# A change to a kernel

A Trainium2 kernel in raw Bass. Each change is traced through the code before it is run; then its result is given, and at the end why.

## The inputs

The reference program's inputs, by name, type and shape:

~~~text
L0_attn_x: float32 [2, 1024, 256]
L0_attn_W_K: float32 [16, 128, 256]
L0_attn_W_Q: float32 [16, 128, 256]
L0_attn_W_V: float32 [16, 128, 256]
L0_attn_W_O: float32 [256, 2048]
L0_ffn_router_weight: float32 [32, 256]
L0_ffn_e_score_correction_bias: float32 [32]
L0_ffn_gate_proj: float32 [32, 128, 256]
L0_ffn_up_proj: float32 [32, 128, 256]
L0_ffn_down_proj: float32 [32, 256, 128]
L0_ffn_shared_gate: float32 [256, 256]
L0_ffn_shared_up: float32 [256, 256]
L0_ffn_shared_down: float32 [256, 256]
~~~

## The kernel

This version passes the check below. Parts that the changes do not touch are left out, as marked.

~~~python
import concourse.bass as bass
import numpy as np
from concourse import mybir
from contextlib import ExitStack
F32 = mybir.dt.float32
F32R = mybir.dt.float32r
BF16 = mybir.dt.bfloat16
ALU = mybir.AluOpType
ACT = mybir.ActivationFunctionType
AX = mybir.AxisListType
P = 128
B, S, D = 2, 1024, 256
H, DH = 16, 128
E, I, SI = 32, 128, 256
G, TOPG, TOPK = 8, 4, 8
SCALE = 2.5
EPS = 1e-5
MASKED = -1.0e30
NEVER = -3.0e38
ND = D // P
NT = S // P
NQ = 512
NC = S // NQ
BC = NQ // P
PAIRS = H // 2
EX = E + SI // I
PAIR = """
# ... lines 28 to 33 left out
START = """
# ... lines 35 to 37 left out
MIDDLE = """
# ... lines 39 to 44 left out
ROUTE = """
# ... lines 46 to 51 left out
LAST = """
# ... lines 53 to 57 left out
def items(order):
    return [(w[0], *(int(i) for i in w[1:].split(".")), *([0] * ("." not in w))) for w in order.split()]
PROJ = [(1, "q", 0), (1, "k", 0), (1, "q", 1), (1, "k", 1),
        (0, "q", 0), (0, "k", 0), (0, "q", 1), (0, "k", 1)] + [(None, "v", n) for n in range(NT // 2)]
NX = len(PROJ)
X_OWN = 4
ROWS = 2 * NT
TRS = 2 * (BC + NT)
BANKED = TRS + 2 * 2 * NC
NP = B * PAIRS
STATS, APPLY = 2 * BC + 1, BC + 4
TILES = 96
PT = TILES // 2
WORD = 16
BIG = 16384.0
RING, WC = 8, 6 * D
WH = WC // 2
GU = 2 * ND * I
PRE = 4
NS = B * NT
NTASK = NS + B * PT
TASKS = [("s", 0, NT), ("m", 0, PT), ("m", 1, PT), ("s", 1, NT)]
TAIL = 36
COMBINE = NT + PT + 6
YQ, GATHERS, FLYING = 4, 32, 4
def task(g):
    for what, b, n in TASKS:
        if g < n:
            return what, b, g
        g -= n
def is_rows(g):
    return NT <= g < NT + B * PT
def step_items(n):
    result = [("A", n + 2, 0)] * (n + 2 < NTASK) + [("C", n, 0)]
    return result + [("E", n + 4, 0)] * is_rows(n + 4) + [("B", n + 1, 0)] * (n + 1 < NTASK)
def after_attention():
    extra = items("N3.0 Y2.1 N3.1 N3.2 N3.3 Y3.0 Y3.1 L1.0 L1.1 M1")
    extra += [("G", 1, n) for n in range(10)] + [("K", 1, 0), ("Q", 1, 0)]
    extra += [("K", 1, n) for n in range(1, 7)] + [("J", 1, 0), ("Z", 1, 0)]
    extra += [("K", 1, n) for n in range(7, 19)]
    result = [extra.pop(0), ("B", 0, 0)]
    for n in range(TAIL):
        step = step_items(n)
        for at in (1, 3) if n < 12 else (2,):
            if extra:
                step.insert(at, extra.pop(0))
        result += step
    assert not extra
    return result
def tail_items():
    result, late = [], [("F", 1, i) for i in range(NT * TOPK)]
    for n in range(TAIL, NTASK):
        result += step_items(n)
        if n >= COMBINE and 2 * (n - COMBINE) < NT * TOPK:
            result += [("F", 0, 2 * (n - COMBINE)), ("F", 0, 2 * (n - COMBINE) + 1)]
        if n >= NT + B * PT:
            result += late[:8]
            del late[:8]
    return result + late
def woven(order, extra):
    result = list(order)
    for n, item in reversed(list(enumerate(extra))):
        result.insert((n + 1) * len(order) // (len(extra) + 1), item)
    return result
START, PAIR, MIDDLE = items(START), items(PAIR), items(MIDDLE)
ROUTE, LAST = items(ROUTE), items(LAST) + after_attention()
SLOTS = woven(PAIR, [("G", 0, n) for n in range(10)] + [("K", 0, 0), ("Q", 0, 0)])
DISPATCH = woven(PAIR, [("K", 0, n) for n in range(1, 19)])
def flat(t):
    return t[:, :, :].rearrange("p a b -> p (a b)")
def walk(order):
    count = {"TW": 0, "V": 0, "XYLMQJZ": 0}
    for kind, k, n in order:
        group = next((g for g in count if kind in g), None)
        yield kind, k, n, count.get(group)
        if group:
            count[group] += 1
def count_of(order, what):
    return next(m for *item, m in walk(order) if tuple(item) == what)
def t_count(k, n):
    return [0, BC, BC + NT, 2 * BC + NT][k] + n
def uses(order):
    return sum(kind in "XYLMQJZ" for kind, _, _ in order)
def runs():
    result, x_before = [], uses(START)
    for first, end, order in [(0, PAIRS - 1, PAIR), (PAIRS - 1, PAIRS, MIDDLE), (PAIRS, PAIRS + 1, ROUTE),
                              (PAIRS + 1, PAIRS + 2, SLOTS), (PAIRS + 2, PAIRS + 3, DISPATCH),
                              (PAIRS + 3, NP - 1, PAIR),
                              (NP - 1, NP, LAST)]:
        result.append((first, end, order, x_before))
        x_before += (end - first) * uses(order)
    return result
RUNS = runs()
X_ROUTE, X_SLOTS, X_LAST = RUNS[2][3], RUNS[3][3], RUNS[-1][3]
def each_pair(engine, pair, unroll_from=NP):
    for first, end, order, x_before in RUNS:
        b = first // PAIRS
        if end - first == 1 or first >= unroll_from:
            for p in range(first, end):
                pair(b, p, order, (p - first) * NX + x_before)
        else:
            with engine.Fori(first, end) as p:
                pair(b, p, order, (p - first) * NX + x_before)
def norm_of(order, half):
    return half + B * NC if order in (ROUTE, LAST) else half
def gathered(i):
    return i % NT, i // NT
def scored(k):
    return ((k + 1) // 2) % 2, (k + 1) % 2, k == 3
def width(r):
    return P * (r + 1)
def layer(nc, x, w_a, w_b, w_o, router, bias, experts, out):
    with ExitStack() as ctx:
        build(nc, ctx, x, w_a, w_b, w_o, router, bias, experts, out)
def build(nc, ctx, x, w_a, w_b, w_o, router, bias, experts, out):
    def sb(name, shape, dt=F32, until=ctx):
        return until.enter_context(nc.sbuf_tensor(name, shape, dt))
    def sem(name):
        return ctx.enter_context(nc.semaphore("s_" + name))
    ws = nc.dram_tensor("ws", [EX, P, WC], F32, kind="Internal").ap()
    xs = [nc.dram_tensor(f"xs_{b}", [TILES * P, D], F32, kind="Internal").ap() for b in range(B)]
    ys = [nc.dram_tensor(f"ys_{b}", [TILES * P, D], F32, kind="Internal").ap() for b in range(B)]
# ... lines 180 to 184 left out
    zero, neg_half = sb("zero", [P, 1]), sb("neg_half", [P, 1])
    xn = sb("xn", [P, NT, D])
    stats, mv = sb("stats", [P, 2, BC, 6]), sb("mv", [P, 2, BC, 2])
    var, inv = sb("var", [P, 2, BC]), sb("inv", [P, 2, BC])
    tmp, tmp2, scale = sb("tmp", [P, 2, BC]), sb("tmp2", [P, 2, BC]), sb("scale", [P, 2, BC])
    raw_a, a_hi, a_lo = sb("raw_a", [P, 1024]), sb("a_hi", [P, 1024], F32R), sb("a_lo", [P, 1024], F32R)
    raw_b, b_hi, b_lo = sb("raw_b", [P, 512]), sb("b_hi", [P, 512], F32R), sb("b_lo", [P, 512], F32R)
    raw_o = sb("raw_o", [P, 2, D])
    o_hi = [sb(f"o_hi{a}", [P, D], F32R) for a in range(2)]
    o_lo = [sb(f"o_lo{a}", [P, D], F32R) for a in range(2)]
    pL_hi, pL_lo = sb("pL_hi", [P, 2 * P], F32R), sb("pL_lo", [P, 2 * P], F32R)
    z_hi, z_lo = sb("z_hi", [P, NQ], F32R), sb("z_lo", [P, NQ], F32R)
# ... lines 197 to 209 left out
    chosen, seen = sb("chosen", [P, NT, E], BF16), sb("seen", [P, NT + 1, E], BF16)
    slots = [sb(f"slots{b}", [P, NT, TOPK], mybir.dt.int32) for b in range(B)]
    ck = [sb(f"ck{b}", [P, NT, TOPK]) for b in range(B)]
    tiles, base, end = sb("tiles", [P, E]), sb("base", [P, E]), sb("end", [P, E])
    number_int = sb("number_int", [1, TILES], mybir.dt.int32)[:, :]
    number, owner = sb("number", [1, TILES]), sb("owner", [1, TILES])
    need = sb("need", [1, TOPK], mybir.dt.int32)
    owners = [sb(f"owners{b}", [1, TILES // WORD], mybir.dt.int32) for b in range(B)]
    bit, gain = sb("bit", [1, TILES]), sb("gain", [1, TILES])
    bits = sb("bits", [1, TILES // WORD])
    ends = [sb(f"ends{b}", [1, E], mybir.dt.int32) for b in range(B)]
    expT_b1, counts_b1 = raw_a[0:E, :], raw_b[:, 0:(NT + 1) * E]
    worst_by, worst = raw_b[0:NT * TOPK, 288:288 + P], raw_b[0:NT * TOPK, 416:417]
    worst_row, worst_of = raw_b[0:1, 424:424 + NT * TOPK], raw_b[0:1, 488:488 + TOPK]
    with ExitStack() as attention:
        prob = [sb(f"prob{c}", [P, BC, NQ * (c + 1)], F32, attention) for c in range(NC)]
# ... lines 226 to 228 left out
        raw = [sb(f"raw{n}", [P, WH], F32, attention) for n in range(2)]
        v_hi = [sb(f"v_hi{a}", [P, NT, DH], F32R, attention) for a in range(2)]
        v_lo = [sb(f"v_lo{a}", [P, NT, DH], F32R, attention) for a in range(2)]
        v_raw = sb("v_raw", [P, NT, DH], F32, attention)
        q_hi = [sb(f"q_hi{a}", [P, S], F32R, attention) for a in range(2)]
        q_lo = [sb(f"q_lo{a}", [P, S], F32R, attention) for a in range(2)]
        k_hi = [sb(f"k_hi{a}", [P, S], F32R, attention) for a in range(2)]
        k_lo = [sb(f"k_lo{a}", [P, S], F32R, attention) for a in range(2)]
    with ExitStack() as routing:
        sb("below_split", [P, 6 * S + 6 * NQ], F32, routing)
        room_b0 = [sb(f"room{n}", [P, S], F32, routing) for n in range(3)]
        counts_b0 = sb("counts", [P, (NT + 1) * E], F32, routing)
        expT_b0 = sb("expT", [E, S], F32, routing)
    ring_cols = sb("ring", [P, RING * WC], F32R)
    ring = [ring_cols[:, n * WC:(n + 1) * WC] for n in range(RING)]
    later = sb("later", [P, 10 * D])
    with ExitStack() as routing:
        room_b1 = [sb(f"late_room{n}", [P, S], F32, routing) for n in range(3)]
    yg = [sb(f"yg{n}", [P, D])[:, :] for n in range(GATHERS // 2)]
    yg += [t[:, d, n * D:(n + 1) * D].bitcast(F32) for t in (xT_hi, xT_lo) for d in range(ND) for n in range(S // D)]
    xq = [sb(f"xq{n}", [P, 4, D])[:, :, :] for n in range(2)]
    xs_hi, xs_lo = [[t[:, n * NQ:(n + 1) * NQ] for n in range(2)] for t in (a_hi, a_lo)]
    sg, h = [[sb(f"{w}{n}", [P, 2 * I])[:, :] for n in range(2)] for w in ("sg", "h")]
    hT_hi, hT_lo = [[sb(f"hT_{w}{n}", [P, 2 * I], F32R)[:, :] for n in range(2)] for w in ("hi", "lo")]
    yq = [sb(f"yq{n}", [P, 4 * D])[:, :] for n in range(YQ)]
    rooms = [[r[:, :] for r in room_b0], [r[:, :] for r in room_b1]]
    rank_parts = [[rooms[b][1][:, n * NQ:(n + 1) * NQ].rearrange("p (t g h) -> p t g h", g=G, h=G)
                   for n in range(2)] for b in range(B)]
    expT, counts = [expT_b0[:, :], expT_b1], [counts_b0[:, :], counts_b1]
    thr_int = slots[0][:, 0, 0:NT]
    ps_s = [ctx.enter_context(nc.psum_tensor(f"ps_s{n}", [P, S], F32)) for n in range(2)]
    ps_t = [ctx.enter_context(nc.psum_tensor(f"ps_t{n}", [P, NQ], F32)) for n in range(2)]
    ps_z = ctx.enter_context(nc.psum_tensor("ps_z", [P, NQ], F32))
    ps_x = ctx.enter_context(nc.psum_tensor("ps_x", [P, NQ], F32))
    ps_gu = [ps_s[n][:, 0:NQ] for n in range(2)]
    ps_xT = [ps_s[n][:, NQ:] for n in range(2)]
    ps_hT = ps_t[0][:, 0:D]
    ps_y = [ps_t[1][:, :], ps_z[:, :]]
    s_const, s_load = sem("const"), [sem(f"load{n}") for n in range(B * NT // 2)]
    s_in, s_router = sem("in"), sem("router")
    s_raw_a, s_raw_b = sem("raw_a"), sem("raw_b")
    s_raw_o = [sem(f"raw_o{a}") for a in range(2)]
    s_stats, s_pow, s_apply = sem("stats"), sem("pow"), sem("apply")
    s_a, s_b, s_v1 = sem("split_a"), sem("split_b"), sem("split_v1")
    s_o = [sem(f"split_o{a}") for a in range(2)]
    s_pool = sem("pool_hi")
    s_scores, s_max, s_exp = sem("scores"), sem("max"), sem("exp")
    s_bank, s_hi, s_bank_free = sem("bank"), sem("pT_hi"), sem("bank_free")
    s_pv = sem("pv")
    s_x, s_x_hi, s_x_free = sem("x"), sem("x_hi"), sem("x_free")
    s_z_hi, s_z_lo = sem("z_hi"), sem("z_lo")
    s_inv = sem("inv_sum")
    s_route, s_seen, s_slots, s_tables = sem("route"), sem("seen"), sem("slots"), sem("tables")
    s_zeroed, s_xs = sem("zeroed"), [[sem("xs0")], [sem(f"xs1_{n}") for n in range(FLYING)]]
    s_raw, s_pre = [sem(f"raw{n}") for n in range(2)], sem("pre_split")
    s_ws = [sem(f"ws{n}") for n in range(2)]
    s_ring, s_w = [sem(f"ring{n}") for n in range(RING)], sem("weights")
    s_xq, s_xT, s_xs_hi, s_xs_lo = [sem(f"xq{n}") for n in range(2)], sem("xT"), sem("xs_hi"), sem("xs_lo")
    s_gu, s_silu, s_h = sem("gu"), sem("silu"), sem("h")
    s_hT, s_hT_hi, s_hT_lo = sem("hT"), sem("hT_hi"), sem("hT_lo")
    s_y, s_y_out, s_y_add = sem("y"), sem("y_out"), sem("y_add")
    s_ys = [sem(f"ys{n}") for n in range(YQ)]
    s_yg, s_acc = [sem(f"yg{n}") for n in range(GATHERS)], sem("acc")
    s_need = sem("need")
    s_out = [sem(f"out{b}") for b in range(B)]
    EXP0, BANK0, PV0, X0, O0 = 2, 2, 3, 1, 1
    WS0 = 16
    CONSTS = 25 + WORD
    X_SCORES = [X0 + x_before + count_of(order, ("M", b, 0)) + 1
                for b, (order, x_before) in enumerate([(ROUTE, X_ROUTE), (LAST, X_LAST)])]
    X_RANKS = [X0 + x_before + count_of(order, ("Q", b, 0)) + 1
               for b, (order, x_before) in enumerate([(SLOTS, X_SLOTS), (LAST, X_LAST)])]
    X_NEED = X0 + X_LAST + count_of(LAST, ("Z", 1, 0)) + 1
    X_TOKENS = X0 + X_LAST + count_of(LAST, ("Y", 2 * NC - 1, ND - 1)) + 1
    def y_done(b, t):
        return 2 * NT + b * TILES + t
    block = ctx.enter_context(nc.Block())
    @block.sync
    def _(sp):
# ... lines 308 to 318 left out
        def store_split(e, p, k, last):
            sp.wait_ge(s_pre, p * PRE + k + 1)
            sp.dma_start(ws[e], split_to[k % 2][:, :].bitcast(F32)).then_inc(s_ws[k % 2], 16)
            if not last:
                sp.dma_start(raw[k % 2][:, :], experts[e + 2]).then_inc(s_raw[k % 2], 16)
        def pair(p, now, then, count):
            sp.wait_ge(s_a, 2 * (p + 1))
            if then is not None:
                sp.dma_start(raw_a[:, :], w_a[then]).then_inc(s_raw_a, 16)
            if count:
                store_split(p * PRE, p, 0, False)
            sp.wait_ge(s_o[1], p + O0)
            sp.dma_start(raw_o[:, 1, :], w_o[now * 2 + 1]).then_inc(s_raw_o[1], 16)
            for k in range(1, 3) if count else ():
                store_split(p * PRE + k, p, k, False)
            sp.wait_ge(s_b, p + 1)
            if then is not None:
                sp.dma_start(raw_b[:, :], w_b[then]).then_inc(s_raw_b, 16)
            sp.wait_ge(s_o[0], p + 1)
            if then is not None:
                sp.dma_start(raw_o[:, 0, :], w_o[then * 2]).then_inc(s_raw_o[0], 16)
            for k in range(3, count):
                store_split(p * PRE + k, p, k, count > PRE and k >= count - 2)
            if count:
                for rows in (*xs, ys[1]):
                    to = rows.rearrange("(i t p) d -> i p t d", i=PAIRS, p=P)[now]
                    sp.dma_start(to, flat(taken).unsqueeze(1).to_broadcast([P, TILES // PAIRS, D]))\
                        .then_inc(s_zeroed, 16)
        with sp.Fori(0, PAIRS - 1) as i:
            pair(i, i, i + 1, PRE)
        pair(PAIRS - 1, PAIRS - 1, 0, PRE + 2)
        with sp.Fori(0, PAIRS - 1) as i:
            pair(PAIRS + i, i, i + 1, 0)
        pair(NP - 1, PAIRS - 1, None, 0)
        def relay(idx):
            sp.wait_ge(s_ring[(idx - 2) % RING], 16 * (idx // RING) + 16)
            sp.sem_inc(s_w, 1)
        def again(place):
            slot = (-1 - place) % RING
            loads = sum((idx - 2) % RING == slot for idx in range(2 + E))
            sp.wait_ge(s_ring[slot], 16 * (loads + place // RING))
            sp.sem_inc(s_w, 1)
        def load(slot, which):
            sp.dma_start(ring[slot].bitcast(F32), ws[which]).then_inc(s_ring[slot], 16)
        def until_done(b, e):
            until = sp.value_load(ends[b][0:1, e:e + 1], min_val=0, max_val=TILES)
            sp.wait_ge(s_y, until + y_done(b, 0))
        for idx in range(2 + E):
            if idx == 0:
# ... lines 368 to 371 left out
            elif RING <= idx < RING + 2:
                sp.wait_ge(s_y, y_done(0, 0))
            elif idx >= RING + 2:
                until_done(0, idx - 2 - RING)
# ... lines 376 to 391 left out
        for n in range(B * NT // 2):
            b, t = divmod(2 * n, NT)
            done = NT * TOPK - NT + t + 2
            sp.wait_ge(s_acc, b * NT * TOPK + done)
            sp.dma_start(out[b, t * P:(t + 2) * P, :].rearrange("(t p) d -> p t d", p=P),
                         acc[:, 2 * n:2 * n + 2, :]).then_inc(s_out[b], 16)
        for b in range(B):
            sp.wait_ge(s_out[b], 16 * NT // 2)
        for n in range(YQ):
            sp.wait_ge(s_ys[n], 16 * B * PT // 2 // YQ)
    @block.gpsimd
    def _(pool):
# ... lines 404 to 414 left out
        pool.sem_inc(s_o[1], O0)
        def split(hi, lo, src, count, done):
            pool.tensor_tensor(hi, src, zero[:, 0:1].to_broadcast([P, src.shape[-1]]),
                               ALU.add).then_inc(s_pool, 1)
            pool.wait_ge(s_pool, count + 1)
            pool.tensor_tensor(lo, src, hi.bitcast(F32), ALU.subtract).then_inc(done, 1)
        def power(q):
            pool.wait_ge(s_stats, (q + 1) * STATS)
            pool.tensor_tensor(inv[:, q % 2, :], var[:, q % 2, :],
                               neg_half[:, 0:1].to_broadcast([P, BC]), ALU.pow).then_inc(s_pow, 1)
        def split_a(count):
            for part in range(2):
                at = slice(part * 512, (part + 1) * 512)
                split(a_hi[:, at], a_lo[:, at], raw_a[:, at], count + part, s_a)
        power(0)
        power(1)
# ... lines 431 to 433 left out
        pool.wait_ge(s_raw_b, 16)
        split(b_hi[:, :], b_lo[:, :], raw_b[:, :], 2, s_b)
        pool.wait_ge(s_raw_o[0], 16)
        split(o_hi[0][:, :], o_lo[0][:, :], raw_o[:, 0, :], 3, s_o[0])
        pool.wait_ge(s_in, 32)
        split(flat(rw_hi), flat(rw_lo), flat(rw), 4, s_router)
# ... lines 440 to 461 left out
        pool.affine_select(out=earlier[:, :, :], in_=earlier[:, :, :], compare_op=ALU.is_gt, fill=0.0,
                           base=0, pattern=[[1, G], [-1, G]], channel_multiplier=0).then_inc(s_const, 1)
        def split_v1(p, count, x_before):
            pool.wait_ge(s_x_free, x_before + X0)
            pool.wait_ge(s_pv, PV0 + p * TRS)
            split(flat(v_hi[1]), flat(v_lo[1]), flat(v_raw), count, s_v1)
        def split_o1(p, count):
            pool.wait_ge(s_raw_o[1], 16 * p + 16)
            pool.wait_ge(s_bank, p * BANKED + 1)
            split(o_hi[1][:, :], o_lo[1][:, :], raw_o[:, 1, :], count, s_o[1])
        def pre_split(p, k, count):
            pool.wait_ge(s_raw[k % 2], 16 * (PRE // 2 * p + k // 2) + 16)
            pool.wait_ge(s_ws[k % 2], 16 * (PRE // 2 * p + k // 2) + WS0)
            split(split_to[k % 2][:, 0:WH], split_to[k % 2][:, WH:], raw[k % 2][:, :], count, s_pre)
        def scatter(b, i):
            t, k = divmod(i, TOPK)
            pool.indirect_dma_start(
                xs[b], bass.IndirectOffsetOnAxis(ap=slots[b][:, t, k:k + 1], axis=0),
                xn[:, t, :], None).then_inc(s_xs[b][i % len(s_xs[b])], 16)
        def paced_scatters(p, values, done):
            for n, v in enumerate(values):
                pool.wait_ge(s_pv, PV0 + p * TRS + v)
                scatter(0, (p - PAIRS - 3) * 16 + done + n)
        def pair(b, p, order, x_before):
            early = b == 0
            n = (6 + PRE) * p + 5 if early else 6 * p + 5 + PRE * PAIRS + 2
            if order is not LAST:
                pool.wait_ge(s_raw_a, 16 * p + 32)
                pool.wait_ge(s_x, x_before)
                split_a(n)
                n += 2
                if order is MIDDLE:
                    power(2)
                    power(3)
                elif order is ROUTE:
                    power(4)
                    power(5)
# ... lines 499 to 508 left out
            if order is LAST:
                return
            dispatching = not early and p >= PAIRS + 3
            if dispatching:
                if p == PAIRS + 3:
                    pool.wait_ge(s_slots, 1)
                    pool.wait_ge(s_zeroed, 16 * (B + 1) * PAIRS)
                paced_scatters(p, range(1, 4), 0)
            pool.wait_ge(s_raw_b, 16 * p + 32)
            pool.wait_ge(s_x, x_before + count_of(order, ("X", X_OWN - 1, 0)) + 1)
            split(b_hi[:, :], b_lo[:, :], raw_b[:, :], n, s_b)
            if dispatching:
                paced_scatters(p, range(5, 13), 3)
            pool.wait_ge(s_raw_o[0], 16 * p + 32)
            pool.wait_ge(s_pv, PV0 + p * TRS + t_count(2, 0) + 1)
            split(o_hi[0][:, :], o_lo[0][:, :], raw_o[:, 0, :], n + 1, s_o[0])
            n += 2
            if dispatching:
                paced_scatters(p, range(14, 19), 11)
            if early:
                for k in range(3, PRE + 2 * (order is MIDDLE)):
                    pre_split(p, k, n)
                    n += 1
        each_pair(pool, pair, PAIRS + 3)
        power(6)
        power(7)
        def gather(b, i):
            t, k = gathered(i)
            n = (b * NT * TOPK + i) % GATHERS
            pool.indirect_dma_start(
                yg[n], None, ys[b],
                bass.IndirectOffsetOnAxis(ap=slots[b][:, t, k:k + 1], axis=0)).then_inc(s_yg[n], 16)
        pool.wait_ge(s_slots, 2)
        for i in range(NT * TOPK):
            if i >= FLYING:
                pool.wait_ge(s_xs[1][i % FLYING], 16 * (i // FLYING))
            scatter(1, i)
        for n in range(YQ):
            pool.wait_ge(s_ys[n], 16 * PT // 2 // YQ)
        for i in range(NT * TOPK):
            if i >= GATHERS:
                pool.wait_ge(s_acc, i - GATHERS + 1)
            gather(0, i)
        pool.wait_ge(s_x_free, X_NEED)
        for k in range(TOPK):
            quad = pool.value_load(need[0:1, k:k + 1], min_val=0, max_val=TILES * P - 1) >> 9
            for n in range(YQ):
                pool.wait_ge(s_ys[n], (((quad + (YQ - n)) >> 2) + PT // 2 // YQ) * 16)
            pool.sem_inc(s_need, 1)
            for t in range(NT):
                i = k * NT + t
                pool.wait_ge(s_acc, NT * TOPK + i - GATHERS + 1)
                gather(1, i)
    @block.tensor
    def _(pe):
        pe.sem_inc(s_pv, PV0)
        pe.wait_ge(s_const, 8)
        def three(to, w_hi, w_lo, m_hi, m_lo, start, stop):
            pe.matmul(to, w_hi, m_hi, start=start, stop=False)
            pe.matmul(to, w_hi, m_lo, start=False, stop=False)
            return pe.matmul(to, w_lo, m_hi, start=False, stop=stop)
        def transpose_xn(q, d, bank):
            for t in range(BC):
                pe.wait_ge(s_apply, (q + 1) * APPLY - BC + t + 1)
                last = pe.transpose(bank[:, t * P:(t + 1) * P],
                                    xn[:, q % NC * BC + t, d * P:(d + 1) * P], ident[:, :])
            last.then_inc(s_x, 1)
        def project(b, n, bank, weights):
            a, what, part = PROJ[n]
            if a == 1:
                pe.wait_ge(s_b, weights)
                w_hi, w_lo = b_hi, b_lo
            else:
                pe.wait_ge(s_a, weights)
                w_hi, w_lo = a_hi, a_lo
            if what == "v":
                for j in range(2):
                    t = b * S + (2 * part + j) * P
                    for d in range(ND):
                        m = slice(512 + d * 2 * DH, 512 + (d + 1) * 2 * DH)
                        last = three(bank[:, j * 2 * DH:(j + 1) * 2 * DH],
                                     xT_hi[:, d, t:t + P], xT_lo[:, d, t:t + P],
                                     w_hi[:, m], w_lo[:, m], d == 0, d == ND - 1)
            else:
                at = 0 if what == "q" else ND * DH
                t = b * S + part * NQ
                for d in range(ND):
                    w = slice(at + d * DH, at + (d + 1) * DH)
                    last = three(bank[:, :], w_hi[:, w], w_lo[:, w], xT_hi[:, d, t:t + NQ],
                                 xT_lo[:, d, t:t + NQ], d == 0, d == ND - 1)
            last.then_inc(s_x, 1)
        def scores(a, r, row, x_need):
# ... lines 601 to 604 left out
            for k0 in range(0, width(r), NQ):
                k1 = max(min(width(r), k0 + NQ), k0 + 2 * P)
                diagonal = k0 <= r * P < k1
                last = three(to[:, k0:k1], q_hi[a][:, q], q_lo[a][:, q], k_hi[a][:, k0:k1],
# ... lines 609 to 613 left out
        def transpose(c, n, bank, use, rows):
            pe.wait_ge(s_bank_free, use + BANK0 - 1)
            pe.wait_ge(s_exp, rows + EXP0)
            for j in range(max(n - c * BC, 0), BC):
                last = pe.transpose(bank[:, j * P:(j + 1) * P], prob[c][:, j, n * P:(n + 1) * P],
                                    ident[:, :])
            last.then_inc(s_bank, 1)
        def times_v(a, c, n, t, t_use):
            pe.wait_ge(s_bank_free, t_use + BANK0 + 1)
            diag = max(n - c * BC, 0)
            if diag == BC - 1:
                m_hi, m_lo, q0 = pL_hi[:, :], pL_lo[:, :], (BC - 2) * P
            else:
                q0 = diag * P
                m_hi, m_lo = pT_hi[t % 3][:, q0:], pT_lo[t % 3][:, q0:]
            three(ps_z[:, q0:], v_hi[a][:, n, :], v_lo[a][:, n, :], m_hi, m_lo, n == 0,
                  n == (c + 1) * BC - 1).then_inc(s_pv, 1)
        def project_out(a, n, bank, use, chunk, weights):
            pe.wait_ge(s_bank_free, use + BANK0 - 1)
            pe.wait_ge(s_z_lo, chunk)
            pe.wait_ge(s_o[a], weights)
            for j in range(2):
                q = slice((2 * n + j) * P, (2 * n + j + 1) * P)
                last = three(bank[:, j * D:(j + 1) * D], z_hi[:, q], z_lo[:, q],
                             o_hi[a][:, :], o_lo[a][:, :], True, True)
            last.then_inc(s_bank, 1)
# ... lines 640 to 656 left out
        def logits(b, c, to):
            at = slice(b * S + c * NQ, b * S + (c + 1) * NQ)
            for d in range(ND):
                last = three(to[0:E, :], rw_hi[:, d, :], rw_lo[:, d, :], xT_hi[:, d, at],
                             xT_lo[:, d, at], d == 0, d == ND - 1)
            last.then_inc(s_x, 1)
        def transpose_scores(to, b):
            for t in range(NT):
                last = pe.transpose(to[:, t * E:(t + 1) * E], expT[b][:, t * P:(t + 1) * P],
                                    ident[0:E, 0:E])
            last.then_inc(s_x, 1)
        def count_ranks(b):
            pe.wait_ge(s_seen, b + 1)
            pe.matmul(ps_x[:, 0:NT * E], ones[:, :], seen[:, 0:NT, :].rearrange("p t e -> p (t e)"),
                      start=True, stop=False)
            pe.matmul(ps_x[:, 0:NT * E], tri[:, :], flat(chosen), start=False, stop=True)
            pe.matmul(ps_x[:, NT * E:(NT + 1) * E], ones[:, :], seen[:, NT, :],
                      start=True, stop=True).then_inc(s_x, 1)
        def turn(to, t, rows):
            pe.transpose(to, t, ident[0:rows, 0:rows]).then_inc(s_x, 1)
        weights, at_tile = {}, {}
        def expert(b, j):
            w, n = divmod(j, WORD)
            if n == 0:
                word = pe.value_load(owners[b][0:1, w:w + 1], min_val=0, max_val=2 ** (WORD + 4) - 1)
                at_tile["word"], at_tile["expert"] = word, pe.snap(word & (E - 1))
            else:
                at_tile["expert"] = pe.snap(at_tile["expert"] + (at_tile["growth"] & 1), min_val=0,
                                            max_val=E - 1)
            at_tile["growth"] = at_tile["word"] >> (5 + n)
            return at_tile["expert"]
        def gate_up(g):
            what, b, i = task(g)
            if g < 2:
                pe.wait_ge(s_exp, NP * ROWS + EXP0 - 1 + g)
            if what == "s":
                if i == 0:
                    pe.wait_ge(s_w, 2 if b == 0 else 2 + E + E - RING + 2)
                if i == 0 and b == 1:
                    pe.wait_ge(s_x_free, X_TOKENS)
                weights[g] = ring[RING - 2:] if b == 0 else [ring[RING - 1], ring[RING - 2]]
# ... lines 698 to 713 left out
                to = ps_gu[g % 2][:, j * 2 * I:(j + 1) * 2 * I].rearrange("p (m i) -> p m i", m=2)
                for d in range(ND):
                    last = three(to, *rows[j][d], hi[:, d], lo[:, d], d == 0, d == ND - 1)
            last.then_inc(s_gu, 1)
        def transpose_rows(g):
            _, b, i = task(g)
            u = g - NT
            if u % 2 == 0:
                pe.wait_ge(s_xq[u // 2 % 2], 16 * (u // 4) + 16)
            for j in range(2):
                for d in range(ND):
                    at = (j * ND + d) * P
                    last = pe.transpose(ps_xT[u % 2][:, at:at + P],
                                        xq[u // 2 % 2][:, u % 2 * 2 + j, d * P:(d + 1) * P], ident[:, :])
            last.then_inc(s_xT, 1)
        def transpose_h(g):
            if g == 0:
                pe.wait_ge(s_bank_free, BANK0 + NP * BANKED)
            pe.wait_ge(s_h, g + 1)
            for j in range(2):
                last = pe.transpose(ps_hT[:, j * I:(j + 1) * I], h[g % 2][:, j * I:(j + 1) * I], ident[:, :])
            last.then_inc(s_hT, 1)
        def down(g):
            what, _, _ = task(g)
            pe.wait_ge(s_hT_lo, g + 1)
            if g == 0:
                pe.wait_ge(s_bank_free, BANK0 + NP * BANKED)
            elif g == 1:
                pe.wait_ge(s_z_lo, NP * 4)
            for j in range(2):
                at = slice(j * I, (j + 1) * I)
                w = weights[g][j]
                hi, lo = w[:, GU:WH], w[:, WH + GU:]
                to = ps_y[g % 2][:, 0:D] if what == "s" else ps_y[g % 2][:, j * D:(j + 1) * D]
                last = three(to, hT_hi[g % 2][:, at], hT_lo[g % 2][:, at], hi, lo,
                             what == "m" or j == 0, what == "m" or j == 1)
                if what == "m":
                    last.then_inc(s_y, 1)
            if what == "s":
                last.then_inc(s_y, 2)
            del weights[g]
        def moe(kind, g):
            if kind == "A":
                gate_up(g)
            elif kind == "B":
                transpose_h(g)
            elif kind == "C":
                down(g)
            elif kind == "E":
                transpose_rows(g)
        for kind, k, n, m in walk(START):
            bank = [ps_x, ps_z][(m or 0) % 2]
            if kind in "XY" and m >= 2:
                pe.wait_ge(s_x_free, X0 + m - 1)
            if kind == "Y":
                transpose_xn(k, n, bank)
            elif kind == "X":
                half = 1 if PROJ[k][1] != "v" and PROJ[k][2] == 1 or k >= X_OWN + 6 else 0
                pe.wait_ge(s_x_free, X0 + count_of(START, ("Y", half, ND - 1)) + 1)
                project(0, k, bank, 1 if k < X_OWN + 4 else 2)
# ... lines 774 to 777 left out
        def pair(b, p, order, x_before):
            then = 1 if order is MIDDLE else b
            for kind, k, n, m in walk(order):
# ... lines 781 to 794 left out
                elif kind == "J":
                    pe.wait_ge(s_slots, k + 1)
                    turn(ps_x[0:NT * TOPK, 0:P], best[:, :, :].rearrange("p t k -> p (t k)"), P)
                elif kind == "Z":
                    turn(ps_x[0:1, 0:NT * TOPK], worst, NT * TOPK)
                elif kind in "ABCE":
                    moe(kind, k)
# ... lines 802 to 807 left out
    def _(act):
        act.dma_start(raw_a[:, :], w_a[0]).then_inc(s_raw_a, 16)
        act.dma_start(raw_b[:, :], w_b[0]).then_inc(s_raw_b, 16)
        act.dma_start(raw_o[:, 0, :], w_o[0]).then_inc(s_raw_o[0], 16)
        act.sem_inc(s_exp, EXP0)
        def xn_high(half, d, bank, use):
            act.wait_ge(s_x, use + 1)
            act.activation(xT_hi[:, d, half * NQ:(half + 1) * NQ], bank[:, :],
                           ACT.Copy).then_inc(s_x_hi, 1)
        def project(n, bank, use):
            a, what, part = PROJ[n]
            act.wait_ge(s_x, use + 1)
            if what == "v":
                src = bank[:, :].rearrange("p (t a h) -> p a t h", t=2, a=2)
                t = slice(2 * part, 2 * part + 2)
                act.activation(v_raw[:, t, :], src[:, 1], ACT.Copy)
                act.activation(v_hi[0][:, t, :], src[:, 0], ACT.Copy).then_inc(s_x_hi, 1)
            elif what == "q":
                act.activation(q_hi[a][:, part * NQ:(part + 1) * NQ], bank[:, :], ACT.Copy,
                               scale=DH ** -0.5).then_inc(s_x_hi, 1)
            else:
                act.activation(k_hi[a][:, part * NQ:(part + 1) * NQ], bank[:, :],
                               ACT.Copy).then_inc(s_x_hi, 1)
        def exponentials(r, row):
            act.wait_ge(s_max, row + 1)
            c, j = r // BC, r % BC
            act.activation(prob[c][:, j, 0:width(r)], ps_s[r % 2][:, 0:width(r)], ACT.Exp,
                           bias=neg_max[:, r:r + 1],
                           accum_out=row_sum[:, c, j:j + 1]).then_inc(s_exp, 1)
        def attend(kind, k, n, m, p):
            c = k % 2
            if kind == "R":
                na, c_, is_next = scored(k)
                r = c_ * BC + n
                exponentials(r, (p + 1) * ROWS + r if is_next else p * ROWS + na * NT + r)
            elif kind == "T":
                t = t_count(k, n)
                act.wait_ge(s_bank, p * BANKED + m + 1)
                act.wait_ge(s_pv, p * TRS + t + PV0 - 2)
                j = max(n - c * BC, 0)
                to = pL_hi[:, P:] if j == BC - 1 else pT_hi[t % 3][:, j * P:]
                act.activation(to, ps_t[m % 2][:, j * P:], ACT.Copy).then_inc(s_hi, 1)
            elif kind == "V" and n == (c + 1) * BC - 1:
                act.wait_ge(s_pv, p * TRS + m + PV0 + 1)
                act.activation(z_hi[:, :], ps_z[:, :], ACT.Copy).then_inc(s_z_hi, 1)
        def load_rows(q):
            b, i = divmod(q, PT // 2)
            if i == 0:
                for signal in s_xs[b]:
                    act.wait_ge(signal, 16 * NT * TOPK // len(s_xs[b]))
            act.dma_start(xq[q % 2], xs[b][i * NQ:(i + 1) * NQ, :].rearrange("(t p) d -> p t d", p=P))\
                .then_inc(s_xq[q % 2], 16)
        def store_rows(q):
            b, i = divmod(q, PT // 2)
            act.wait_ge(s_y_out, 2 * q + 2)
            act.dma_start(ys[b][i * NQ:(i + 1) * NQ, :].rearrange("(t p) d -> p t d", p=P),
                          yq[q % YQ].rearrange("p (t d) -> p t d", d=D)).then_inc(s_ys[q % YQ], 16)
        def moe(kind, g):
            what, b, i = task(g)
            u = g - NT
            if kind == "A":
                act.wait_ge(s_gu, g + 1)
                act.activation(sg[g % 2].rearrange("p (j i) -> p j i", j=2),
                               ps_gu[g % 2].rearrange("p (j m i) -> p j m i", j=2, m=2)[:, :, 0],
                               ACT.Silu).then_inc(s_silu, 1)
                if g == 0:
                    for q in range(2):
                        load_rows(q)
            elif kind == "B":
                act.wait_ge(s_hT, g + 1)
                if g >= 2:
                    act.wait_ge(s_y, 2 * g - 2)
                act.activation(hT_hi[g % 2], ps_hT, ACT.Copy).then_inc(s_hT_hi, 1)
                if 2 <= u <= B * PT and u % 2 == 0:
                    store_rows(u // 2 - 1)
            elif kind == "C" and what == "m":
                act.wait_ge(s_y, 2 * g + 2)
                q = u // 2
                if q >= YQ and u % 2 == 0:
                    act.wait_ge(s_ys[q % YQ], 16 * (q // YQ))
                act.activation(yq[q % YQ][:, u % 2 * NQ:(u % 2 + 1) * NQ], ps_y[g % 2],
                               ACT.Copy).then_inc(s_y_out, 1)
            elif kind == "E":
                act.wait_ge(s_xT, u + 1)
                act.wait_ge(s_gu, g - 1)
                act.activation(xs_hi[g % 2], ps_xT[u % 2], ACT.Copy).then_inc(s_xs_hi, 1)
                if u % 2 and u // 2 + 2 < B * PT // 2:
                    load_rows(u // 2 + 2)
        for kind, k, n, m in walk(START):
            bank = [ps_x, ps_z][(m or 0) % 2]
            if kind == "Y":
                xn_high(k, n, bank, m)
# ... lines 900 to 903 left out
        def pair(_, p, order, x_before):
            for kind, k, n, m in walk(order):
# ... lines 906 to 919 left out
                elif kind == "J":
                    act.wait_ge(s_x, x_before + m + 1)
                    act.activation(worst_by, ps_x[0:NT * TOPK, 0:P], ACT.Copy).then_inc(s_x_hi, 1)
                elif kind == "Z":
                    act.wait_ge(s_x, x_before + m + 1)
                    act.activation(worst_row, ps_x[0:1, 0:NT * TOPK], ACT.Copy).then_inc(s_x_hi, 1)
                elif kind in "ABCE":
                    moe(kind, k)
# ... lines 928 to 934 left out
    def _(dve):
        dve.sem_inc(s_bank_free, BANK0)
        dve.sem_inc(s_x_free, X0)
        def norm(q, stage):
            k, tile = q % 2, q % (B * NC) * BC
            if stage < 2 and q < B * NC:
                dve.wait_ge(s_load[2 * q + stage], 16)
            if stage < 2:
                own = q * STATS
                for t in range(2 * stage, 2 * stage + 2):
                    dve.bn_stats(stats[:, k, t, :], acc[:, tile + t, :]).then_inc(s_stats, 1)
                if stage == 1:
                    dve.wait_ge(s_stats, own + BC)
                    for t in range(BC):
                        dve.bn_aggr(mv[:, k, t, :], stats[:, k, t, :]).then_inc(s_stats, 1)
                    dve.wait_ge(s_stats, own + 2 * BC)
                    dve.tensor_scalar(var[:, k, :], mv[:, k, :, 1], EPS, None,
                                      ALU.add).then_inc(s_stats, 1)
                return
            if stage == 2:
                own = q * APPLY
                dve.wait_ge(s_pow, q + 1)
                dve.tensor_tensor(tmp[:, k, :], inv[:, k, :], inv[:, k, :],
                                  ALU.mult).then_inc(s_apply, 1)
                dve.wait_ge(s_apply, own + 1)
                dve.tensor_tensor(tmp2[:, k, :], tmp[:, k, :], var[:, k, :],
                                  ALU.mult).then_inc(s_apply, 1)
                dve.wait_ge(s_apply, own + 2)
                dve.tensor_scalar(tmp[:, k, :], tmp2[:, k, :], -0.5, 1.5, ALU.mult, ALU.add)\
                    .then_inc(s_apply, 1)
                dve.wait_ge(s_apply, own + 3)
                dve.tensor_tensor(scale[:, k, :], inv[:, k, :], tmp[:, k, :],
                                  ALU.mult).then_inc(s_apply, 1)
                dve.wait_ge(s_apply, own + 4)
            for t in range(2 * stage - 4, 2 * stage - 2):
                dve.tensor_scalar(xn[:, q % NC * BC + t, :], acc[:, tile + t, :], mv[:, k, t, 0:1],
                                  scale[:, k, t:t + 1], ALU.subtract, ALU.mult).then_inc(s_apply, 1)
        def xn_low(half, d, bank, use):
            at = slice(half * NQ, (half + 1) * NQ)
            dve.wait_ge(s_x_hi, use + 1)
            dve.tensor_tensor(xT_lo[:, d, at], bank[:, :], xT_hi[:, d, at].bitcast(F32),
                              ALU.subtract).then_inc(s_x_free, 1)
        def project(n, bank, use):
            a, what, part = PROJ[n]
            dve.wait_ge(s_x_hi, use + 1)
            if what == "v":
                src = bank[:, :].rearrange("p (t a h) -> p a t h", t=2, a=2)
                t = slice(2 * part, 2 * part + 2)
                dve.tensor_tensor(v_lo[0][:, t, :], src[:, 0], v_hi[0][:, t, :].bitcast(F32),
                                  ALU.subtract).then_inc(s_x_free, 1)
            elif what == "q":
                at = slice(part * NQ, (part + 1) * NQ)
                dve.scalar_tensor_tensor(q_lo[a][:, at], bank[:, :], DH ** -0.5,
                                         q_hi[a][:, at].bitcast(F32), ALU.mult,
                                         ALU.subtract).then_inc(s_x_free, 1)
            else:
                at = slice(part * NQ, (part + 1) * NQ)
                dve.tensor_tensor(k_lo[a][:, at], bank[:, :], k_hi[a][:, at].bitcast(F32),
                                  ALU.subtract).then_inc(s_x_free, 1)
        def maximum(r, row):
            dve.wait_ge(s_scores, row + 1)
            dve.tensor_reduce(neg_max[:, r:r + 1], ps_s[r % 2][:, 0:width(r)], AX.X, ALU.max,
                              negate=True).then_inc(s_max, 1)
# ... lines 998 to 1028 left out
        def step(*instructions):
            nonlocal routed
            for instruction in instructions:
                instruction.then_inc(s_route, 1)
            routed += len(instructions)
        def ready():
            dve.wait_ge(s_route, routed)
        m4 = biased[:, :, :].rearrange("p t (g k) -> p t g k", k=E // G)
        def route(b, stage):
# ... lines 1038 to 1055 left out
            elif stage == 3:
                if b == 0:
                    for n in range(2):
                        dve.wait_ge(s_ws[n], 16 * (EX // 2) + WS0)
                    dve.wait_ge(s_zeroed, 16 * (B + 1) * PAIRS)
                above, level = rank_parts[b]
                other = group[:, :, :].unsqueeze(2).to_broadcast([P, NT, G, G])
# ... lines 1063 to 1101 left out
        def dispatch(b, stage):
# ... lines 1103 to 1151 left out
            else:
# ... lines 1153 to 1160 left out
                if stage == 18:
                    ready()
                    step(dve.tensor_scalar(owner[:, :], owner[:, :], E - 1.0, None, ALU.min))
                    ready()
                    step(dve.tensor_tensor(gain[:, 1:], owner[:, 1:], owner[:, 0:TILES - 1], ALU.subtract))
# ... lines 1166 to 1173 left out
        written = {}
        def last_write(b, t, signal, count):
            if (b, t) in written:
                dve.wait_ge(*written[b, t])
            written[b, t] = signal, count
        def moe(kind, g):
            what, b, i = task(g)
# ... lines 1181 to 1189 left out
            elif kind == "B":
                dve.wait_ge(s_hT_hi, g + 1)
                dve.tensor_tensor(hT_lo[g % 2], ps_hT, hT_hi[g % 2].bitcast(F32),
                                  ALU.subtract).then_inc(s_hT_lo, 1)
            elif kind == "C" and what == "s":
                if g == 0:
                    dve.wait_ge(s_bank_free, BANK0 + NP * BANKED)
                dve.wait_ge(s_y, 2 * g + 2)
                last_write(b, i, s_y_add, b * NT + i + 1)
                to = acc[:, b * NT + i, :]
# ... lines 1200 to 1204 left out
        def combine(b, i):
            t, k = gathered(i)
            at = b * NT * TOPK + i
            dve.wait_ge(s_yg[at % GATHERS], 16 * (at // GATHERS) + 16)
            last_write(b, t, s_acc, at + 1)
            to = acc[:, b * NT + t, :]
            dve.scalar_tensor_tensor(to, yg[at % GATHERS], ck[b][:, t, k:k + 1], to,
                                     ALU.mult, ALU.add).then_inc(s_acc, 1)
        for kind, k, n, m in walk(START):
            bank = [ps_x, ps_z][(m or 0) % 2]
            if kind == "N":
                norm(k, n)
            elif kind == "Y":
                xn_low(k, n, bank, m)
            elif kind == "X":
                project(k, bank, m)
            elif kind == "R":
                maximum(n, n)
        dve.wait_ge(s_in, 32)
        dve.wait_ge(s_const, CONSTS)
        def pair(b, p, order, x_before):
            for kind, k, n, m in walk(order):
                if kind == "N":
                    if n == 0 and order is LAST and k >= NC:
                        use = count_of(order, ("W", k, 1)) + 1
                        dve.wait_ge(s_bank_free, BANK0 + p * BANKED + use)
                    if n == 2 and order is LAST and k == NC:
                        dve.wait_ge(s_xs[0][0], 16 * NT * TOPK)
                    norm(norm_of(order, k), n)
                elif kind == "X":
                    project(k, ps_x, x_before + m)
                elif kind == "Y":
                    xn_low(k, n, ps_x, x_before + m)
                elif kind == "L":
                    dve.wait_ge(s_x_hi, x_before + m + 1)
                    part = expT[k][:, n * NQ:(n + 1) * NQ]
                    dve.tensor_scalar(part, part, 1.0, None, ALU.add).then_inc(s_x_free, 1)
                elif kind == "M":
                    dve.wait_ge(s_x_hi, x_before + m + 1)
                    dve.reciprocal(flat(score), flat(score)).then_inc(s_x_free, 1)
                elif kind == "G":
                    route(k, n)
                elif kind == "K":
                    dispatch(k, n)
                elif kind == "Q":
                    dve.wait_ge(s_x_hi, x_before + m + 1)
# ... lines 1251 to 1254 left out
                elif kind == "J":
                    dve.wait_ge(s_x_hi, x_before + m + 1)
                    dve.tensor_reduce(worst, worst_by, AX.X, ALU.min).then_inc(s_x_free, 1)
                elif kind == "Z":
                    dve.wait_ge(s_x_hi, x_before + m + 1)
                    step(dve.tensor_reduce(worst_of, worst_row.rearrange("p (t k) -> p k t", k=TOPK),
                                           AX.X, ALU.min))
                    ready()
                    dve.tensor_scalar(need[:, :], worst_of, -1.0, BIG,
# ... lines 1264 to 1274 left out
def kernel(**inputs):
    import concourse.bacc as bacc
    from concourse.bass_utils import run_bass_kernel_spmd
    def by_chunk(w):
        w = np.swapaxes(w, -1, -2)
        w = w.reshape(*w.shape[:-2], ND, P, w.shape[-1])
        return np.swapaxes(w, -3, -2)
    a = {k: np.asarray(v) for k, v in inputs.items()}
    wq, wk, wv = (by_chunk(a["L0_attn_W_" + n]) for n in "QKV")
# ... lines 1284 to 1287 left out
    def shared(w):
        return w.reshape(SI // I, I, D)
    gate = by_chunk(np.concatenate([a["L0_ffn_gate_proj"], shared(a["L0_ffn_shared_gate"])]))
    up = by_chunk(np.concatenate([a["L0_ffn_up_proj"], shared(a["L0_ffn_shared_up"])]))
# ... lines 1292 to 1305 left out
    args = [nc.dram_tensor(k, v.shape, mybir.dt.from_np(v.dtype), kind="ExternalInput").ap()
            for k, v in arrays.items()]
    out = nc.dram_tensor("out_dram", (B, S, D), F32, kind="ExternalOutput").ap()
# ... lines 1309 to 1312 left out
~~~

## The check

Each version is built for the chip and then run in the instruction-level simulator with its race detector on. The run must end, and the outputs must be finite and agree with the reference within bounds. A version can fail by a data race, a semaphore race, a deadlock, NaN or inf, wrong values, a read of memory that it has not written, or a refusal by the build. The simulator fills memory that was never written with NaN and refuses most reads of bytes that still belong to an earlier tile.

## Change 1, to the kernel above

~~~diff
--- before.py
+++ after.py
@@ -79,7 +79,8 @@
 TASKS = [("s", 0, NT), ("m", 0, PT), ("m", 1, PT), ("s", 1, NT)]
 TAIL = 36
 COMBINE = NT + PT + 6
-YQ, GATHERS, FLYING = 4, 32, 4
+YQ, GATHERS = 4, 64
+SCATTER_FROM, GATHER_FROM = 15, NT + PT + 3
 def task(g):
     for what, b, n in TASKS:
         if g < n:
@@ -88,8 +89,8 @@
 def is_rows(g):
     return NT <= g < NT + B * PT
 def step_items(n):
-    result = [("A", n + 2, 0)] * (n + 2 < NTASK) + [("C", n, 0)]
-    return result + [("E", n + 4, 0)] * is_rows(n + 4) + [("B", n + 1, 0)] * (n + 1 < NTASK)
+    result = [("A", n + 2, 0)] * (n + 2 < NTASK) + [("E", n + 4, 0)] * is_rows(n + 4)
+    return result + [("B", n + 1, 0)] * (n + 1 < NTASK) + [("C", n, 0)]
 def after_attention():
     extra = items("N3.0 Y2.1 N3.1 N3.2 N3.3 Y3.0 Y3.1 L1.0 L1.1 M1")
     extra += [("G", 1, n) for n in range(10)] + [("K", 1, 0), ("Q", 1, 0)]
@@ -244,8 +245,12 @@
     later = sb("later", [P, 10 * D])
     with ExitStack() as routing:
         room_b1 = [sb(f"late_room{n}", [P, S], F32, routing) for n in range(3)]
-    yg = [sb(f"yg{n}", [P, D])[:, :] for n in range(GATHERS // 2)]
+    yg = [sb(f"yg{n}", [P, D])[:, :] for n in range(16)]
     yg += [t[:, d, n * D:(n + 1) * D].bitcast(F32) for t in (xT_hi, xT_lo) for d in range(ND) for n in range(S // D)]
+    yg += [t[:, n * D:(n + 1) * D] for t, count in ((later, 10), (raw_a, 4)) for n in range(count)]
+    yg += [xn[:, t, :] for t in range(NT)]
+    yg += [t[:, n * D:(n + 1) * D].bitcast(F32) for t in (b_hi, b_lo) for n in range(2)]
+    yg += [t[:, :].bitcast(F32) for t in (*o_hi, *o_lo)] + [raw_o[:, a, :] for a in range(2)]
     xq = [sb(f"xq{n}", [P, 4, D])[:, :, :] for n in range(2)]
     xs_hi, xs_lo = [[t[:, n * NQ:(n + 1) * NQ] for n in range(2)] for t in (a_hi, a_lo)]
     sg, h = [[sb(f"{w}{n}", [P, 2 * I])[:, :] for n in range(2)] for w in ("sg", "h")]
@@ -279,7 +284,7 @@
     s_z_hi, s_z_lo = sem("z_hi"), sem("z_lo")
     s_inv = sem("inv_sum")
     s_route, s_seen, s_slots, s_tables = sem("route"), sem("seen"), sem("slots"), sem("tables")
-    s_zeroed, s_xs = sem("zeroed"), [[sem("xs0")], [sem(f"xs1_{n}") for n in range(FLYING)]]
+    s_zeroed, s_xs = sem("zeroed"), [sem(f"xs{b}") for b in range(B)]
     s_raw, s_pre = [sem(f"raw{n}") for n in range(2)], sem("pre_split")
     s_ws = [sem(f"ws{n}") for n in range(2)]
     s_ring, s_w = [sem(f"ring{n}") for n in range(RING)], sem("weights")
@@ -477,7 +482,7 @@
             t, k = divmod(i, TOPK)
             pool.indirect_dma_start(
                 xs[b], bass.IndirectOffsetOnAxis(ap=slots[b][:, t, k:k + 1], axis=0),
-                xn[:, t, :], None).then_inc(s_xs[b][i % len(s_xs[b])], 16)
+                xn[:, t, :], None).then_inc(s_xs[b], 16)
         def paced_scatters(p, values, done):
             for n, v in enumerate(values):
                 pool.wait_ge(s_pv, PV0 + p * TRS + v)
@@ -532,6 +537,8 @@
         each_pair(pool, pair, PAIRS + 3)
         power(6)
         power(7)
+        def behind_task(g):
+            pool.wait_ge(s_y, 2 * g + 2)
         def gather(b, i):
             t, k = gathered(i)
             n = (b * NT * TOPK + i) % GATHERS
@@ -540,14 +547,13 @@
                 bass.IndirectOffsetOnAxis(ap=slots[b][:, t, k:k + 1], axis=0)).then_inc(s_yg[n], 16)
         pool.wait_ge(s_slots, 2)
         for i in range(NT * TOPK):
-            if i >= FLYING:
-                pool.wait_ge(s_xs[1][i % FLYING], 16 * (i // FLYING))
+            behind_task(SCATTER_FROM + i // 2)
             scatter(1, i)
+        pool.wait_ge(s_xs[1], 16 * NT * TOPK)
         for n in range(YQ):
             pool.wait_ge(s_ys[n], 16 * PT // 2 // YQ)
         for i in range(NT * TOPK):
-            if i >= GATHERS:
-                pool.wait_ge(s_acc, i - GATHERS + 1)
+            behind_task(GATHER_FROM + i // 2)
             gather(0, i)
         pool.wait_ge(s_x_free, X_NEED)
         for k in range(TOPK):
@@ -557,7 +563,8 @@
             pool.sem_inc(s_need, 1)
             for t in range(NT):
                 i = k * NT + t
-                pool.wait_ge(s_acc, NT * TOPK + i - GATHERS + 1)
+                pool.wait_ge(s_acc, i + 1)
+                behind_task(min(GATHER_FROM + (NT * TOPK + i) // 2, NT + B * PT - 1))
                 gather(1, i)
     @block.tensor
     def _(pe):
@@ -729,13 +736,16 @@
         def transpose_h(g):
             if g == 0:
                 pe.wait_ge(s_bank_free, BANK0 + NP * BANKED)
+            else:
+                pe.wait_ge(s_hT_lo, g)
             pe.wait_ge(s_h, g + 1)
             for j in range(2):
                 last = pe.transpose(ps_hT[:, j * I:(j + 1) * I], h[g % 2][:, j * I:(j + 1) * I], ident[:, :])
             last.then_inc(s_hT, 1)
         def down(g):
             what, _, _ = task(g)
-            pe.wait_ge(s_hT_lo, g + 1)
+            if g == NTASK - 1:
+                pe.wait_ge(s_hT_lo, g + 1)
             if g == 0:
                 pe.wait_ge(s_bank_free, BANK0 + NP * BANKED)
             elif g == 1:
@@ -853,8 +863,7 @@
         def load_rows(q):
             b, i = divmod(q, PT // 2)
             if i == 0:
-                for signal in s_xs[b]:
-                    act.wait_ge(signal, 16 * NT * TOPK // len(s_xs[b]))
+                act.wait_ge(s_xs[b], 16 * NT * TOPK)
             act.dma_start(xq[q % 2], xs[b][i * NQ:(i + 1) * NQ, :].rearrange("(t p) d -> p t d", p=P))\
                 .then_inc(s_xq[q % 2], 16)
         def store_rows(q):
@@ -1229,7 +1238,7 @@
                         use = count_of(order, ("W", k, 1)) + 1
                         dve.wait_ge(s_bank_free, BANK0 + p * BANKED + use)
                     if n == 2 and order is LAST and k == NC:
-                        dve.wait_ge(s_xs[0][0], 16 * NT * TOPK)
+                        dve.wait_ge(s_xs[0], 16 * NT * TOPK)
                     norm(norm_of(order, k), n)
                 elif kind == "X":
                     project(k, ps_x, x_before + m)
~~~

### Trace

1. The diff, hunk by hunk.
 - Constants: `GATHERS` 32 to 64, `FLYING` dropped, `SCATTER_FROM` = 15 and `GATHER_FROM` = 8+48+3 = 59 added.
 - `step_items`: order A, C, E, B becomes A, E, B, C, on every engine that walks the list.
 - `yg`: 32 new slots over `later`, `raw_a`, `xn`, `b_hi`, `b_lo`, `o_hi`, `o_lo`, `raw_o`.
 - `s_xs[1]`: four semaphores become one; `scatter`, `load_rows` and the DVE wait follow the new form.
 - Pool: `behind_task` paces scatters and gathers on `s_y`; the `s_acc` waits change.
 - PE: `transpose_h(g)` waits `s_hT_lo` at g; `down` keeps that wait only for the last task.

2. Number of gather slots. 16 plus the `xT` pieces (2·2·4 = 16) is 32; `later` 10 and `raw_a` 4 give 46; `xn` 8 gives 54; `b_hi`/`b_lo` 4 gives 58; `o_hi`/`o_lo` 4 and `raw_o` 2 give 64. This equals `GATHERS`, and `s_yg` has 64 semaphores. Each slice is 256 fp32 columns.

3. Are the new slots still in use when a gather writes? Gather 0 waits `s_y` ≥ 2·59+2 = 120, so PE has run through task 59. PE has by then finished the projections from `b_hi`/`b_lo`, the `project_out` reads of `o_hi`/`o_lo`, and the transposes of `xn` and of `expT_b1` in `raw_a`. The Pool reads of `raw_o` end in splits whose `s_o` PE waited for. The other reader of `xn` is the scatter DMA, closed by `pool.wait_ge(s_xs[1], 16 * NT * TOPK)`. `worst_by` and `counts_b1` lie in `raw_b`, which is not used as a slot. No printed line reads `later`; hidden lines are not guessed at.

4. Slot reuse by batch 1. Gather (1, i) has n = (64+i) % 64 = i, last read by combine (0, i), which raises `s_acc` to i+1. The wait is `s_acc` ≥ i+1: for i = 0 it is 1, for i = 30 it is 31, for i = 63 it is 64. Each closes its own slot.

5. One semaphore for 64 scatters. The Trainium skill warns that DMAs in flight sharing a semaphore make an intermediate count ambiguous. Both `load_rows` and the new Pool wait ask for 16·64 = 1024, the whole sum, so no partial count is relied on.

6. Can the pacing wait on something later? Scatter 63 waits on task 15+31 = 46. ACT needs the batch 1 rows at load q = 24, issued at E with u = 45, g = 53, so in step 49; down(46) lies earlier. Gather (0, i) waits on task 59+i//2, and its combine is at step 62+i//2, after that. Gather (1, 63) is capped at task 103, and batch 1 combines begin at step 104. The pacing itself makes no cycle.

7. PE without the wait in `down`. Step n now runs transpose_h(n+1), then down(n). transpose_h(n+1) waits `s_hT_lo` ≥ n+1, the very value down(n) used to ask for. Step 0: transpose_h(1) waits for 1, then down(0). Step 9: transpose_h(10) waits for 10, then down(9). Step 111 has no B, and the retained `if g == NTASK - 1` waits for 112. The same wait holds back the overwrite of `ps_hT` until DVE has read the previous contents. This closes.

8. ACT's B item under the new order. It has `act.wait_ge(s_y, 2 * g - 2)`: at step 9, g = 10, it asks for 18, meaning tasks 0 to 8 are down. PE issued down(8) in step 8. That wait is met, and `hT_hi[0]` is free.

9. The B item then does more: `if 2 <= u <= B * PT and u % 2 == 0: store_rows(u // 2 - 1)`. `store_rows(q)` starts with `act.wait_ge(s_y_out, 2 * q + 2)`. Who increments `s_y_out`? The printed increment is `ACT.Copy).then_inc(s_y_out, 1)` in ACT's own C item for an "m" task. Is that C item before the B item that waits for it?

10. By hand. Tasks 0 to 7 are "s" and add nothing to `s_y_out`. Step 8 on ACT: A(10), E(12), B(9), C(8). B(9) has u = 1 and makes no store; C(8) copies u = 0 and brings `s_y_out` to 1. Step 9: A(11), E(13), B(10), C(9). B(10) has u = 2, so store_rows(0) waits for `s_y_out` ≥ 2. The second increment is that of C(9), u = 1, which follows in the same ACT stream. In the former order C(9) came before B(10), so the count was already on its way to 2.

11. Can something else supply the count or change the order? Step 9 is below `TAIL` = 36, so it is in `after_attention`; the insertions at places 1 and 3 give A, extra, E, extra, B, C and keep B before C. The extras (N, Y, L, M, G, K, Q, J, Z) do not touch `s_y_out` in the printed ACT lines. DVE's printed C path handles "s" and names `s_y_add`. Parts of DVE's `moe` and of ACT's `pair` and tail loop are left out, but ACT's whole `moe` is printed and the dispatch line `moe(kind, k)` shows the item order. The Trainium skill states that ACT's queue is strict FIFO, and a sequencer held at a wait does not pass it to reach the later copy.

12. What stops then? PE can run down(9), but later transposes need ACT's `hT_hi`, and a coming `gate_up` lacks its activations. Pool waits at scatter 0 for `s_y` ≥ 32, which is task 15. That point is never reached, so the scatters, gathers and output stores all starve.

13. Remaining look at E moved ahead of C. ACT's E at step n waits `s_gu` ≥ g-1 = n+3, which gate_up(n+2) in the same step supplies. Its `load_rows` follows ACT's own wait on `s_xT`. These hold.

14. Weighing. The slots, counts and pacing close by steps 2 to 7, and the removed `s_hT_lo` wait is replaced. The ACT self-wait at step 9 depends on no timing and comes before any new scatter or gather is issued. The forecast is a hang: ACT waits in store_rows(0) for an increment that only its own next item would make.

Verdict before the run: it deadlocks (chance of passing: 3 in 100).

### Result

The version deadlocked.

~~~text
DeadlockException: Deadlock detected!
simulate(): machine quiescent with 5 timeline(s) still parked — deadlock:
  Core 0: ACT waits for an instruction of its own.
  The program has branches, so an instruction said to be still to come may never run.
  Core 0: ACT is stuck at I-20696 (DMACopy, kernel.py:872): s_y_out (Sem170) is 1 and must be >= 2. ACT I-20698 (Activation, kernel.py:897) would add 1, but comes 1 instruction after this wait, on the same engine; 94 more instructions would add to it.
  Core 0: SP is stuck at I-303 (DMACopy, kernel.py:367): s_y (Sem169) is 22 and must be >= 24. PE I-8066 (Matmult, kernel.py:576) would add 1, but comes 7 instructions after I-8049, where PE is stuck; 193 more instructions would add to it.
  Core 0: PE is stuck at I-8049 (EventSemaphore, just before kernel.py:743): s_hT_lo (Sem168) is 11 and must be >= 12. DVE I-23755 (TensorTensor, kernel.py:1201) would add 1, but comes 6 instructions after I-23745, where DVE is stuck; 100 more instructions would add to it.
  Core 0: PL is stuck at I-1775 (EventSemaphore, just before kernel.py:483): s_slots (Sem139) is 1 and must be >= 2. DVE I-23805 (TensorScalarPtr, kernel.py:1146) would add 1, but comes 37 instructions after I-23745, where DVE is stuck.
  Core 0: DVE is stuck at I-23745 (EventSemaphore, just before kernel.py:1196): s_silu (Sem164) is 12 and must be >= 13. ACT I-20700 (Activation, kernel.py:879) would add 1, but comes 2 instructions after I-20696, where ACT is stuck; 99 more instructions would add to it.
~~~

## Trying a fix

Steps 9 and 10 found it: ACT's `s_y_out` is 1, must reach 2, and the next copy comes 1 instruction later. The new `step_items` order set it off. Shifting the store one B item later places it behind both copies and keeps that order.

~~~diff
--- before.py
+++ after.py
@@ -888,5 +888,5 @@
                     act.wait_ge(s_y, 2 * g - 2)
                 act.activation(hT_hi[g % 2], ps_hT, ACT.Copy).then_inc(s_hT_hi, 1)
-                if 2 <= u <= B * PT and u % 2 == 0:
+                if 3 <= u <= B * PT + 1 and u % 2 == 1:
                     store_rows(u // 2 - 1)
             elif kind == "C" and what == "m":
~~~

B at u = 3 now stores q = 0 after C at u = 1. The last store, q = 47, falls at u = 97, task 105, in step 104, before DVE's batch 1 combines of that step, so all 48 stores remain and no cycle appears. The risk is a fault that the early hang hid, most likely a gather slot in `later` or another reused buffer whose accesses stand in left-out lines. Chance of passing: 85 in 100.

The patched version passed the check.

The pass confirms that the shifted store closes ACT's self-wait and that no hidden fault surfaces in the simulator, the reuse of `later` included; the patched version was not run on a chip. The patch cures the fault and keeps the new order, slots and pacing. It gives up only an earlier place for each store; the end of ACT's "m" C item, for odd u, is another place to mend.

## Why change 1 failed

A wait for at least a count is met only if enough increments can come without anything that stands after the wait in the waiting stream. Only ACT's own C item raises `s_y_out`, so both copies that a store counts must come before the B item that stores. Before the change C(9) preceded B(10), which protected `store_rows(0)`.

The deciding rule comes from the code and the message. The Trainium skill's DMA page says that a DMA's semaphore wait happens on the issuing sequencer before dispatch, and its PSUM page calls ScalarE's queue strict FIFO, so a chip would hang too (not run).

The trace in hindsight. The forecast was right. Steps 9 and 10 decided it, and the message prints the values they derived.

Step 12 is false where it says "Pool waits at scatter 0 for `s_y` ≥ 32". Pool stands earlier, at `pool.wait_ge(s_slots, 2)`, with `s_slots` at 1. The message also gives how far PE came: `s_y` = 22 shows that eleven tasks, 0 to 10, were down before PE parked at `transpose_h(12)`.

The patched version keeps the slots, pacing and `s_hT_lo` waits of steps 2 to 7, so its pass supports those closures in the simulator only. Step 3 left the unprinted readers of `later` open; step 11 had parts of `pair` and the tail loop left out, and the message confirms the item order.

To carry over. When a software-pipelined step's items are reordered, walk each engine's own stream and check that every wait can still reach its count without an increment from an item that now follows the wait on that engine, or from another engine's instruction that depends on such an item.
